# Smaller fixed edge buckets per node block, with an overflow region in the record scratch and a conditional loop that folds overflow edges in before the main aggregation

A Trainium2 kernel in raw Bass, reviewed for correctness before it was run.

## The reference

~~~python
import numpy as np
import jax
import jax.numpy as jnp
def _softmax(x, axis=-1):
    return jax.nn.softmax(x, axis=axis)
def _gelu(x):
    return jax.nn.gelu(x, approximate=True)
def _silu(x):
    return jax.nn.silu(x)
def _sigmoid(x):
    return jax.nn.sigmoid(x)
def _layernorm(x, axis=-1, eps=1e-05):
    m = jnp.mean(x, axis=axis, keepdims=True)
    v = jnp.var(x, axis=axis, keepdims=True)
    return (x - m) / jnp.sqrt(v + eps)
def _scatter_add(tgt, idx, src, axis=0):
    return tgt.at[idx].add(src)
def _segment_sum(src, seg, n):
    return jax.ops.segment_sum(src, seg, n)
kernel_name = 'mk_gnn_ffn_d1_gnn_r32_0b92a2'
def setup_inputs(seed: int=0):
    np.random.seed(seed)
    _w = jnp.asarray
    def _rec_inputs():
        import jax
        import jax.numpy as jnp
        _gk = jax.random.key(seed)
        x = -0.0002117 + 1 * jax.random.normal(jax.random.fold_in(_gk, 1), (3125, 256), jnp.float32)
        src = jax.random.randint(jax.random.fold_in(_gk, 2), (50000,), 0, 3125, jnp.int32)
        dst = jnp.minimum((3125 * jax.random.uniform(jax.random.fold_in(_gk, 3), (50000,)) ** 2.0).astype(jnp.int32), 99999)
        _o = jnp.argsort(dst, stable=True)
        src = src[_o]
        dst = dst[_o]
        edge_weight = jax.random.uniform(jax.random.fold_in(_gk, 12), (50000,), jnp.float32, 0.0, 1)
        return (x, src, dst, edge_weight)
    x, src, dst, edge_weight = _rec_inputs()
    def _L0_gnn_setup():
        import jax, jax.numpy as jnp
        import numpy as np
        N_NODES = 3125
        N_EDGES = 100000
        D_IN = 256
        D_OUT = 256
        key = jax.random.key(seed)
        k1, k2, k3, k4, k5 = jax.random.split(key, 5)
        x = jax.random.normal(k1, (N_NODES, D_IN), dtype=jnp.float32)
        edge_row = jax.random.randint(k2, (N_EDGES,), 0, N_NODES, dtype=jnp.int32)
        edge_col = jax.random.randint(k3, (N_EDGES,), 0, N_NODES, dtype=jnp.int32)
        edge_val = jax.random.uniform(k4, (N_EDGES,), dtype=jnp.float32)
        limit = 1.414 * np.sqrt(6.0 / (D_IN + D_OUT))
        weight = jax.random.uniform(k5, (D_IN, D_OUT), dtype=jnp.float32, minval=-limit, maxval=limit)
        b = jnp.zeros((D_OUT,), dtype=jnp.float32)
        return {'x': x, 'edge_row': edge_row, 'edge_col': edge_col, 'edge_val': edge_val, 'weight': weight, 'b': b}
    _L0_gnn_all = _L0_gnn_setup()
    _L0_gnn_in = {k: v for k, v in _L0_gnn_all.items() if k in ('weight', 'b')}
    del _L0_gnn_all
    def _L0_ffn_setup():
        import jax, jax.numpy as jnp
        import numpy as np
        NUM_EXPERTS = 8
        TOP_K = 2
        B, S, D = (8, 256, 256)
        def _moe(tokens, router_w, w1, b1, w2, b2):
            N = tokens.shape[0]
            E = router_w.shape[0]
            logits = tokens.astype(jnp.float32) @ router_w.astype(jnp.float32).T
            probs = jax.nn.softmax(logits, axis=-1)
            rw, re = jax.lax.top_k(probs, TOP_K)
            if TOP_K > 1:
                rw = rw / jnp.maximum(rw.sum(-1, keepdims=True), 1e-12)
            rw = rw.astype(tokens.dtype)
            combine = jnp.zeros((N, E), tokens.dtype).at[jnp.arange(N)[:, None], re].set(rw)
            out = tokens
            for e in range(E):
                h = jax.nn.gelu(tokens @ w1[e] + b1[e], approximate=False)
                y = h @ w2[e] + b2[e]
                out = out + combine[:, e:e + 1] * y
            return out
        key = jax.random.key(seed)
        ks = jax.random.split(key, 4)
        scale = 1.0 / np.sqrt(D).astype(np.float32)
        return {'input_embeddings': jax.random.normal(ks[0], (B, S, D), jnp.float32), 'router_w': jax.random.normal(ks[1], (NUM_EXPERTS, D), jnp.float32) * scale, 'w1': jax.random.normal(ks[2], (NUM_EXPERTS, D, D), jnp.float32) * scale, 'b1': jnp.zeros((NUM_EXPERTS, D), jnp.float32), 'w2': jax.random.normal(ks[3], (NUM_EXPERTS, D, D), jnp.float32) * scale, 'b2': jnp.zeros((NUM_EXPERTS, D), jnp.float32)}
    _L0_ffn_all = _L0_ffn_setup()
    _L0_ffn_in = {k: v for k, v in _L0_ffn_all.items() if k in ('router_w', 'w1', 'b1', 'w2', 'b2')}
    del _L0_ffn_all
    return {'x': x, 'src': src, 'dst': dst, 'edge_weight': edge_weight, 'L0_gnn_weight': _L0_gnn_in['weight'], 'L0_gnn_b': _L0_gnn_in['b'], 'L0_ffn_router_w': _L0_ffn_in['router_w'], 'L0_ffn_w1': _L0_ffn_in['w1'], 'L0_ffn_b1': _L0_ffn_in['b1'], 'L0_ffn_w2': _L0_ffn_in['w2'], 'L0_ffn_b2': _L0_ffn_in['b2']}
def reference(x, src, dst, edge_weight, L0_gnn_weight, L0_gnn_b, L0_ffn_router_w, L0_ffn_w1, L0_ffn_b1, L0_ffn_w2, L0_ffn_b2):
    import jax
    import jax.numpy as jnp
    def _L0_gnn_ref(x, edge_row, edge_col, edge_val, weight, b):
        import jax, jax.numpy as jnp
        import numpy as np
        N_NODES = 3125
        N_EDGES = 100000
        D_IN = 256
        D_OUT = 256
        h = jnp.matmul(x, weight)
        msgs = edge_val[:, None] * h[edge_col]
        out = jax.ops.segment_sum(msgs, edge_row, num_segments=N_NODES)
        return out + b
    def _L0_ffn_ref(input_embeddings, router_w, w1, b1, w2, b2):
        import jax, jax.numpy as jnp
        import numpy as np
        NUM_EXPERTS = 8
        TOP_K = 2
        B, S, D = (8, 256, 256)
        def _moe(tokens, router_w, w1, b1, w2, b2):
            N = tokens.shape[0]
            E = router_w.shape[0]
            logits = tokens.astype(jnp.float32) @ router_w.astype(jnp.float32).T
            probs = jax.nn.softmax(logits, axis=-1)
            rw, re = jax.lax.top_k(probs, TOP_K)
            if TOP_K > 1:
                rw = rw / jnp.maximum(rw.sum(-1, keepdims=True), 1e-12)
            rw = rw.astype(tokens.dtype)
            combine = jnp.zeros((N, E), tokens.dtype).at[jnp.arange(N)[:, None], re].set(rw)
            out = tokens
            for e in range(E):
                h = jax.nn.gelu(tokens @ w1[e] + b1[e], approximate=False)
                y = h @ w2[e] + b2[e]
                out = out + combine[:, e:e + 1] * y
            return out
        b, s, d = input_embeddings.shape
        tokens = input_embeddings.reshape(b * s, d)
        return _moe(tokens, router_w, w1, b1, w2, b2).reshape(b, s, d)
    x = x + _L0_gnn_ref(_layernorm(x, axis=-1), src, dst, edge_weight, L0_gnn_weight, L0_gnn_b)
    x = x + _L0_ffn_ref(_layernorm(x, axis=-1)[None], L0_ffn_router_w, L0_ffn_w1, L0_ffn_b1, L0_ffn_w2, L0_ffn_b2)[0]
    return x
_drawn_inputs = setup_inputs
def setup_inputs(seed=0):
    import zlib
    import numpy as np
    out = dict(_drawn_inputs(seed))
    spreads = {'L0_gnn_b': (0.0, 0.1), 'L0_ffn_b1': (0.0, 0.701), 'L0_ffn_b2': (0.0, 0.476)}
    factors = {}
    for name, (base, spread) in spreads.items():
        noise = np.random.default_rng([zlib.crc32(name.encode()), seed]).standard_normal(out[name].shape)
        drawn = base * np.exp(spread * noise) if base else spread * noise
        out[name] = jnp.asarray(drawn.astype(out[name].dtype))
    for name, factor in factors.items():
        out[name] = (out[name] * factor).astype(out[name].dtype)
    return out
~~~

## The kernel before

This version passed the check below.

~~~python
import concourse.bass as bass
from concourse import mybir
from contextlib import ExitStack
def build_gnn_moe(nc, x, src, dst, edge_weight, gnn_w, gnn_b, router_w, w1, b1, w2, b2,
                  out, rec_dram, h_dram):
    fp32 = mybir.dt.float32
    i32 = mybir.dt.int32
    u32 = mybir.dt.uint32
    u8 = mybir.dt.uint8
    ALU = mybir.AluOpType
    ACT = mybir.ActivationFunctionType
    AX = mybir.AxisListType
    P = 128
    N, D = x.shape
    E = src.shape[0]
    NE = router_w.shape[0]
    KC = D // P
    NB = 25
    BN = N // NB
    EC = -(-E // P)
    EL = E - (P - 1) * EC
    CH = 17
    CAP = CH * P
    LB = -(-N // P)
    LR = N - (LB - 1) * P
    MAGIC = 12582912.0
    with ExitStack() as ctx:
        def sb(name, shape, dt=fp32):
            return ctx.enter_context(nc.sbuf_tensor(name, shape, dt))
        def pb(name, shape, dt=fp32):
            return ctx.enter_context(nc.psum_tensor(name, shape, dt))
        def sem(name):
            return ctx.enter_context(nc.semaphore(name))
        ident = sb("ident", [P, P])
        lower = sb("lower", [P, P])
        ones = sb("ones", [P, P])
        iota_row = sb("iota_row", [P, P])
        src_i = sb("src_i", [P, EC], i32)
        dst_i = sb("dst_i", [P, EC], i32)
        ew = sb("ew", [P, EC])
        srcf = sb("srcf", [P, EC])
        blk = sb("blk", [P, EC])
        onehot = sb("onehot", [P, NB, EC])
        rank = sb("rank", [P, 2, EC])
        posf = sb("posf", [P, EC])
        pos = sb("pos", [P, EC], i32)
        rec = sb("rec", [P, EC, 4])
        rowcnt = sb("rowcnt", [P, NB])
        rowbase = sb("rowbase", [P, NB])
        blkbase = sb("blkbase", [P, NB])
        xt = sb("xt", [P, LB, D])
        xpb = sb("xpb", [P, NB, D])
        gw = sb("gw", [P, KC, D])
        gb_row = sb("gb_row", [1, D])
        gb = sb("gb", [P, D])
        rw_n = sb("rw_n", [NE, D])
        rwT = sb("rwT", [P, KC, NE])
        w1s = sb("w1s", [P, NE, KC, D])
        w2s = sb("w2s", [P, NE, KC, D])
        b1n = sb("b1n", [NE * KC, P])
        b1T = sb("b1T", [P, NE * KC])
        b2s = sb("b2s", [NE, D])
        st = sb("st", [P, 2, 6])
        mv = sb("mv", [P, 2, 2])
        rstd = sb("rstd", [P, 2, 1])
        tmp1 = sb("tmp1", [P, 2, 1])
        stx = sb("stx", [P, LB, 6])
        mvx = sb("mvx", [P, LB, 2])
        varx = sb("varx", [P, LB])
        meanx = sb("meanx", [P, LB])
        rsx = sb("rsx", [P, LB])
        tmpx = sb("tmpx", [P, LB])
        ones_e = rec[:, :, 3]
        xh = sb("xh", [P, 2, D])
        xhT = sb("xhT", [P, 2, KC, P])
        hs = sb("hs", [P, 2, D])
        recb = sb("recb", [P, 2, CH * 4])
        S = sb("S", [P, 2, CH, P])
        G = sb("G", [P, CH, D])
        zero = G[:, :, :].rearrange("p c d -> p (c d)")[:, 0:NB * CH * 4]
        x1 = sb("x1", [P, 2, D])
        x2 = sb("x2", [P, 2, D])
        x2T = sb("x2T", [P, 2, KC, P])
        acc = sb("acc", [P, 2, D])
        hT = sb("hT", [P, 2, KC, P])
        sm = sb("sm", [P, 2, 64])
        lg = sb("lg", [P, 2, NE])
        idx8 = sb("idx8", [P, 2, 8], u32)
        combT = sb("combT", [NE, 2, P])
        pagg = [pb(f"pagg{i}", [P, 512]) for i in range(2)]
        ptr = pb("ptr", [P, 512])
        pmisc = pb("pmisc", [P, 512])
        ph = [pb(f"ph{i}", [P, 512]) for i in range(2)]
        py = [pb(f"py{i}", [P, 512]) for i in range(2)]
        s_turn = sem("s_turn")
        s_edges = sem("s_edges")
        s_x = sem("s_x")
        s_xpb = sem("s_xpb")
        s_w = sem("s_w")
        s_pool0 = sem("s_pool0")
        s_const = sem("s_const")
        s_ms = sem("s_ms")
        s_zero = sem("s_zero")
        s_dve = sem("s_dve")
        s_cnt = sem("s_cnt")
        s_base = sem("s_base")
        s_pos = sem("s_pos")
        s_scat = sem("s_scat")
        s_setT = sem("s_setT")
        s_setC = sem("s_setC")
        s_xh = sem("s_xh")
        s_xhT = sem("s_xhT")
        s_xhTc = sem("s_xhTc")
        s_hp = sem("s_hp")
        s_hc = sem("s_hc")
        s_hst = [sem(f"s_hst{i}") for i in range(2)]
        s_xpbready = sem("s_xpbready")
        s_rec = [sem(f"s_rec{i}") for i in range(2)]
        s_G = [sem(f"s_G{i}") for i in range(CH)]
        s_S = sem("s_S")
        s_mm = sem("s_mm")
        s_x1 = sem("s_x1")
        s_x2 = sem("s_x2")
        s_x2T = sem("s_x2T")
        s_x2Tc = sem("s_x2Tc")
        s_lg = sem("s_lg")
        s_mx = sem("s_mx")
        s_lgc = sem("s_lgc")
        s_ex = sem("s_ex")
        s_comb = sem("s_comb")
        s_cT = sem("s_cT")
        s_cTc = sem("s_cTc")
        s_yb = sem("s_yb")
        s_h1 = sem("s_h1")
        s_gelu = sem("s_gelu")
        s_y = sem("s_y")
        s_yacc = sem("s_yacc")
        s_out = [sem(f"s_out{i}") for i in range(2)]
        block = ctx.enter_context(nc.Block())
        def pairs(eng, body, first=0, last=NB):
            b = first
            while b < 2 or b % 2:
                body(b, b % 2)
                b += 1
            turns = (last - b) // 2
            if turns:
                with eng.Fori(0, turns) as i:
                    body(i * 2 + b, 0)
                    body(i * 2 + (b + 1), 1)
            b += 2 * turns
            if b < last:
                body(b, 0)
        def apart(eng):
            eng.sem_inc(s_turn, 1)
        def wait(eng, s, n):
            if not isinstance(n, int) or n > 0:
                eng.wait_ge(s, n)
        class Chain:
            def __init__(self, eng):
                self.eng, self.base, self.n = eng, 0, 0
            def __call__(self, ins):
                self.n += 1
                ins.then_inc(s_dve, 1)
                self.eng.wait_ge(s_dve, self.base + self.n)
        @block.sync
        def _(sp):
            for tile, dram in ((src_i, src), (dst_i, dst), (ew, edge_weight)):
                if tile is src_i:
                    sp.wait_ge(s_ms, 3)
                sp.dma_start(tile[0:P - 1, :], dram[0:(P - 1) * EC].rearrange("(p f) -> p f", f=EC)).then_inc(s_edges, 16)
                sp.dma_start(tile[P - 1:P, 0:EL], dram[(P - 1) * EC:E].rearrange("(p f) -> p f", p=1)).then_inc(s_edges, 16)
            sp.wait_ge(s_ms, 5)
            sp.dma_start(xt[:, 0:LB - 1, :], x[0:(LB - 1) * P, :].rearrange("(b p) d -> p b d", p=P)).then_inc(s_x, 16)
            sp.dma_start(xt[0:LR, LB - 1, :], x[(LB - 1) * P:N, :]).then_inc(s_x, 16)
            sp.dma_start(gw[:, :, :], gnn_w.rearrange("(c k) n -> k c n", k=P)).then_inc(s_w, 16)
            sp.dma_start(gb_row[:, :], gnn_b.rearrange("(a n) -> a n", a=1)).then_inc(s_w, 16)
            sp.dma_start(rw_n[:, :], router_w).then_inc(s_w, 16)
            sp.dma_start(b1n[:, :], b1.rearrange("e (c k) -> (e c) k", k=P)).then_inc(s_w, 16)
            sp.dma_start(b2s[:, :], b2).then_inc(s_w, 16)
            sp.dma_start(w1s[:, :, :, :].rearrange("k e c n -> k (e c) n"), w1.rearrange("e (c k) n -> k (e c) n", k=P)).then_inc(s_w, 16)
            sp.dma_start(w2s[:, :, :, :].rearrange("k e c n -> k (e c) n"), w2.rearrange("e (c k) n -> k (e c) n", k=P)).then_inc(s_w, 16)
            sp.dma_start(xpb[0:BN, :, :], x.rearrange("(b p) d -> p b d", p=BN)).then_inc(s_xpb, 16)
            def store_h(b, q):
                sp.wait_ge(s_hc, b + 1)
                sp.dma_start(h_dram[bass.ds(b * P, P), :], hs[:, q, :]).then_inc(s_hst[q], 16)
            pairs(sp, store_h, last=LB)
            sp.wait_ge(s_scat, 16 * EC)
            def load_rec(b, q):
                wait(sp, s_mm, CH * (b - 1))
                sp.dma_start(recb[:, q, :], rec_dram[bass.ds(b * CAP, CAP), :].rearrange("(p c) w -> p (c w)", p=P))\
                  .then_inc(s_rec[q], 16)
            def store_out(b, q):
                sp.wait_ge(s_yacc, (NE + 1) * (b + 1))
                sp.dma_start(out[bass.ds(b * BN, BN), :], acc[0:BN, q, :]).then_inc(s_out[q], 16)
            load_rec(0, 0)
            load_rec(1, 1)
            def step(b, q):
                store_out(b - 2, q)
                load_rec(b, q)
            def step(b, q):
                load_rec(b, q)
                if isinstance(b, int) and b - 3 < 0:
                    return
                store_out(b - 3, 1 - q)
            step(2, 0)
            pairs(sp, step, first=3)
            for b in range(NB - 3, NB):
                store_out(b, b % 2)
            sp.wait_ge(s_out[0], 16 * ((NB + 1) // 2))
            sp.wait_ge(s_out[1], 16 * (NB // 2))
        @block.gpsimd
        def _(pool):
            pool.memset(dst_i[:, :], 0).then_inc(s_ms, 1)
            pool.memset(ew[:, :], 0.0).then_inc(s_ms, 1)
            pool.memset(src_i[:, :], N).then_inc(s_ms, 1)
            pool.memset(xt[:, LB - 1, :], 0.0).then_inc(s_ms, 1)
            pool.memset(xpb[:, :, :], 0.0).then_inc(s_ms, 1)
            pool.memset(ident[:, :], 0.0).then_inc(s_pool0, 1)
            pool.memset(ones[:, :], 1.0).then_inc(s_pool0, 1)
            pool.memset(zero, 0.0).then_inc(s_pool0, 1)
            pool.iota(iota_row[:, :], pattern=[[1, P]], base=0, channel_multiplier=0,
                      allow_small_or_imprecise_dtypes=True).then_inc(s_pool0, 1)
            pool.wait_ge(s_pool0, 4)
            pool.affine_select(out=ident[:, :], in_=ident[:, :], compare_op=ALU.not_equal, fill=1.0,
                               base=0, pattern=[[-1, P]], channel_multiplier=1).then_inc(s_const, 1)
            pool.affine_select(out=lower[:, :], in_=ones[:, :], compare_op=ALU.is_gt, fill=0.0,
                               base=0, pattern=[[1, P]], channel_multiplier=-1).then_inc(s_const, 1)
            pool.dma_start(rec_dram.rearrange("(p r) w -> p (r w)", p=P), zero).then_inc(s_zero, 16)
            pool.wait_ge(s_zero, 16)
            pool.wait_ge(s_pos, 1)
            for f in range(EC):
                n = P if f < EL else P - 1
                pool.indirect_dma_start(rec_dram[:, :], bass.IndirectOffsetOnAxis(ap=pos[0:n, f:f + 1], axis=0),
                                        rec[0:n, f, :], None).then_inc(s_scat, 16)
            pool.wait_ge(s_hst[0], 16 * ((LB + 1) // 2))
            pool.wait_ge(s_hst[1], 16 * (LB // 2))
            def gather(b, q):
                pool.wait_ge(s_rec[q], ((b - q) * 8 + 16) if isinstance(b, int) else (b - q) * 8 + 16)
                for c in range(CH):
                    if c in (0, CH // 2):
                        wait(pool, s_mm, CH * (b - 1) + (CH // 2 if c == 0 else CH))
                        apart(pool)
                    pool.indirect_dma_start(
                        G[:, c, :], None, h_dram[:, :],
                        bass.IndirectOffsetOnAxis(ap=recb[:, q, 4 * c:4 * c + 1].bitcast(i32), axis=0)).then_inc(s_G[c], 16)
            gather(0, 0)
            pairs(pool, gather, first=1)
        @block.vector
        def _(dve):
            chain = Chain(dve)
            v = nc.vector
            def rsqrt_steps(y, var, t):
                chain(v.tensor_scalar(var, var, 1e-5, None, ALU.add))
                chain(v.tensor_single_scalar(t.bitcast(i32), var.bitcast(i32), 1, ALU.arith_shift_right))
                chain(v.tensor_scalar(y.bitcast(i32), t.bitcast(i32), -1.0, 1597463007.0, ALU.mult, ALU.add))
                for _ in range(3):
                    chain(v.tensor_tensor(t, y, y, ALU.mult))
                    chain(v.scalar_tensor_tensor(t, t, -0.5, var, ALU.mult, ALU.mult))
                    chain(v.scalar_tensor_tensor(y, t, 1.5, y, ALU.add, ALU.mult))
            RS = 12
            dve.wait_ge(s_edges, 96)
            dve.wait_ge(s_const, 2)
            chain(v.tensor_copy(srcf[:, :], src_i[:, :]))
            chain(v.tensor_scalar(posf[:, :], srcf[:, :], 1.0 / BN, -(BN - 1) / (2.0 * BN), ALU.mult, ALU.add))
            chain(v.tensor_scalar(blk[:, :], posf[:, :], MAGIC, MAGIC, ALU.add, ALU.subtract))
            v.scalar_tensor_tensor(rec[:, :, 1], blk[:, :], -float(BN), srcf[:, :], ALU.mult, ALU.add)
            v.tensor_copy(rec[:, :, 0].bitcast(i32), dst_i[:, :])
            v.tensor_copy(rec[:, :, 2], ew[:, :])
            v.memset(ones_e, 1.0)
            for b in range(NB):
                last = v.tensor_scalar(onehot[:, b, :], blk[:, :], float(b), 0.0, ALU.is_equal, ALU.add,
                                       accum_out=rowcnt[:, b:b + 1])
            last.then_inc(s_cnt, 1)
            chain(v.memset(posf[:, :], 0.0))
            dve.wait_ge(s_base, 1)
            for b in range(NB):
                ins = v.tensor_scalar(rowbase[:, b:b + 1], pmisc[:, b:b + 1], float(b * CAP - 1), None, ALU.add)
            chain(ins)
            for b in range(NB):
                chain(v.tensor_tensor_scan(rank[:, b % 2, :], ones_e, onehot[:, b, :], rowbase[:, b:b + 1],
                                           ALU.mult, ALU.add))
                v.copy_predicated(posf[:, :], onehot[:, b, :].bitcast(i32), rank[:, b % 2, :])
            chain(v.memset(st[:, 0, :], 0.0))
            v.tensor_copy(pos[:, :], posf[:, :]).then_inc(s_pos, 1)
            dve.wait_ge(s_x, 32)
            for b in range(LB):
                ins = v.bn_stats(stx[:, b, :], xt[:, b, :])
            chain(ins)
            for b in range(LB):
                ins = v.bn_aggr(mvx[:, b, :], stx[:, b, :])
            chain(ins)
            chain(v.tensor_copy(varx[:, :], mvx[:, :, 1]))
            v.tensor_copy(meanx[:, :], mvx[:, :, 0])
            rsqrt_steps(rsx[:, :], varx[:, :], tmpx[:, :])
            def norm(b, q):
                wait(dve, s_xhT, b - 1)
                v.tensor_scalar(xh[:, q, :], xt[:, b, :], meanx[:, bass.ds(b, 1)], rsx[:, bass.ds(b, 1)], ALU.subtract, ALU.mult)\
                 .then_inc(s_xh, 1)
            pairs(dve, norm, last=LB)
            dve.wait_ge(s_xpb, 16)
            dve.wait_ge(s_setC, 3)
            v.tensor_tensor(xpb[:, :, :], xpb[:, :, :], gb[:, None, :].to_broadcast([P, NB, D]), ALU.add)\
             .then_inc(s_xpbready, 1)
            dve.wait_ge(s_xpbready, 1)
            base1 = chain.n
            PRE, ROUT = 2 + RS, 8
            def select(b, q):
                dve.wait_ge(s_rec[q], (b - q) * 8 + 16)
                wait(dve, s_mm, CH * (b - 1))
                for c in range(CH):
                    v.tensor_scalar(S[:, q, c, :], iota_row[:, :], recb[:, q, 4 * c + 1:4 * c + 2],
                                    recb[:, q, 4 * c + 2:4 * c + 3], ALU.is_equal, ALU.mult).then_inc(s_S, 1)
            def pre(b, q):
                chain.base, chain.n = base1 + (PRE + ROUT) * b, 0
                dve.wait_ge(s_mm, CH * (b + 1))
                v.tensor_tensor(x1[:, q, :], pagg[q][:, 0:D], xpb[:, b, :], ALU.add).then_inc(s_x1, 1)
                dve.wait_ge(s_x1, b + 1)
                chain(v.bn_stats(st[:, q, :], x1[:, q, :]))
                apart(dve)
                chain(v.bn_aggr(mv[:, q, :], st[:, q, :]))
                rsqrt_steps(rstd[:, q, :], mv[:, q, 1:2], tmp1[:, q, :])
                v.tensor_scalar(x2[:, q, :], x1[:, q, :], mv[:, q, 0:1], rstd[:, q, :], ALU.subtract, ALU.mult)\
                 .then_inc(s_x2, 1)
                assert chain.n == PRE
            def route(b, q):
                chain.base, chain.n = base1 + (PRE + ROUT) * b + PRE, 0
                t = sm[:, q, :]
                dve.wait_ge(s_lgc, b + 1)
                v.reduce_max(t[:, 0:1], lg[:, q, :], AX.X, negate=True).then_inc(s_mx, 1)
                wait(dve, s_out[q], (b - q) * 8)
                chain(v.tensor_tensor(acc[:, q, :], x1[:, q, :], x2[:, q, :], ALU.add))
                dve.wait_ge(s_ex, b + 1)
                chain(v.reciprocal(t[:, 1:2], t[:, 2:3]))
                chain(v.tensor_scalar(t[:, 8:16], t[:, 16:24], t[:, 1:2], None, ALU.mult))
                apart(dve)
                chain(v.max(t[:, 24:32], t[:, 8:16]))
                apart(dve)
                v.max_index(idx8[:, q, :], t[:, 24:32], t[:, 8:16])
                chain(v.tensor_scalar(t[:, 3:4], t[:, 24:25], t[:, 25:26], 1e-12, ALU.add, ALU.max))
                v.tensor_copy(t[:, 4:6], idx8[:, q, 0:2])
                chain(v.reciprocal(t[:, 6:7], t[:, 3:4]))
                chain(v.tensor_scalar(t[:, 32:34], t[:, 24:26], t[:, 6:7], None, ALU.mult))
                v.tensor_scalar(t[:, 40:48], iota_row[:, 0:NE], t[:, 4:5], t[:, 32:33], ALU.is_equal, ALU.mult)
                chain(v.tensor_scalar(t[:, 48:56], iota_row[:, 0:NE], t[:, 5:6], t[:, 33:34], ALU.is_equal, ALU.mult))
                v.tensor_tensor(t[:, 56:64], t[:, 40:48], t[:, 48:56], ALU.add).then_inc(s_comb, 1)
                assert chain.n == ROUT, chain.n
            def experts(b, q):
                dve.wait_ge(s_comb, b + 1)
                for e in range(NE):
                    dve.wait_ge(s_y, NE * b + e + 1)
                    wait(dve, s_yacc, (NE + 1) * b + e)
                    v.scalar_tensor_tensor(acc[:, q, :], py[e % 2][:, 0:D], sm[:, q, 56 + e:57 + e], acc[:, q, :],
                                           ALU.mult, ALU.add).then_inc(s_yacc, 1)
                dve.wait_ge(s_yb, b + 1)
                dve.wait_ge(s_yacc, (NE + 1) * b + NE)
                v.tensor_tensor(acc[:, q, :], acc[:, q, :], pmisc[:, 256:512], ALU.add).then_inc(s_yacc, 1)
            select(0, 0)
            select(1, 1)
            pre(0, 0)
            def step(b, q):
                if not (isinstance(b, int) and b == NB - 1):
                    select(b + 1, 1 - q)
                route(b - 1, 1 - q)
                experts(b - 1, 1 - q)
                pre(b, q)
            pairs(dve, step, first=1, last=NB - 1)
            step(NB - 1, (NB - 1) % 2)
            route(NB - 1, (NB - 1) % 2)
            experts(NB - 1, (NB - 1) % 2)
        @block.scalar
        def _(act):
            a = nc.scalar
            act.wait_ge(s_setT, 1)
            a.copy(gb[:, :], ptr[:, 256:512]).then_inc(s_setC, 1)
            a.copy(rwT[:, :, :].rearrange("k c e -> k (c e)"), ptr[:, 64:64 + KC * NE]).then_inc(s_setC, 1)
            a.copy(b1T[:, :], ptr[:, 96:96 + NE * KC]).then_inc(s_setC, 1)
            def h_rows(b, q):
                act.wait_ge(s_xhT, b + 1)
                wait(act, s_hp, b - 1)
                a.copy(xhT[:, q, :, :].rearrange("k c n -> k (c n)"), ph[q][:, 0:KC * P]).then_inc(s_xhTc, 1)
                act.wait_ge(s_hp, b + 1)
                wait(act, s_hst[q], (b - q) * 8)
                a.copy(hs[:, q, :], py[q][:, 0:D]).then_inc(s_hc, 1)
            pairs(act, h_rows, last=LB)
            def ffn(b, q):
                act.wait_ge(s_x2T, b + 1)
                wait(act, s_h1, NE * (b - 1))
                a.copy(x2T[:, q, :, :].rearrange("k c n -> k (c n)"), ptr[:, 0:KC * P]).then_inc(s_x2Tc, 1)
                act.wait_ge(s_lg, b + 1)
                a.copy(lg[:, q, :], pmisc[:, 0:NE]).then_inc(s_lgc, 1)
                act.wait_ge(s_mx, b + 1)
                a.activation(sm[:, q, 16:24], lg[:, q, :], ACT.Exp, bias=sm[:, q, 0:1], scale=1.0,
                             accum_out=sm[:, q, 2:3]).then_inc(s_ex, 1)
                for e in range(NE):
                    act.wait_ge(s_h1, NE * b + e + 1)
                    wait(act, s_y, NE * b + e - 1)
                    for m in range(KC):
                        ins = a.activation(hT[:, e % 2, m, :], ph[e % 2][:, m * P:(m + 1) * P], ACT.Gelu,
                                           bias=b1T[:, e * KC + m:e * KC + m + 1], scale=1.0)
                    ins.then_inc(s_gelu, 1)
                act.wait_ge(s_cT, b + 1)
                a.copy(combT[:, q, :], ptr[0:NE, 256:256 + P]).then_inc(s_cTc, 1)
            pairs(act, ffn)
        @block.tensor
        def _(pe):
            t = nc.tensor
            pe.wait_ge(s_cnt, 1)
            pe.wait_ge(s_const, 2)
            t.matmul(pmisc[:, 0:NB], lhsT=lower[:, :], rhs=rowcnt[:, :], start=True, stop=True).then_inc(s_base, 1)
            pe.wait_ge(s_w, 112)
            t.matmul(ptr[:, 256:512], lhsT=ones[0:1, :], rhs=gb_row[:, :], start=True, stop=True)
            for c in range(KC):
                t.transpose(ptr[:, 64 + c * NE:64 + (c + 1) * NE], rw_n[:, c * P:(c + 1) * P], ident[0:NE, 0:NE])
            t.transpose(ptr[:, 96:96 + NE * KC], b1n[:, :], ident[0:NE * KC, 0:NE * KC]).then_inc(s_setT, 1)
            def h_rows(b, q):
                pe.wait_ge(s_xh, b + 1)
                wait(pe, s_xhTc, b - 1)
                for c in range(KC):
                    ins = t.transpose(ph[q][:, c * P:(c + 1) * P], xh[:, q, c * P:(c + 1) * P], ident[:, :])
                ins.then_inc(s_xhT, 1)
                pe.wait_ge(s_xhTc, b + 1)
                wait(pe, s_hc, b - 1)
                for c in range(KC):
                    ins = t.matmul(py[q][:, 0:D], lhsT=xhT[:, q, c, :], rhs=gw[:, c, :], start=(c == 0), stop=(c == KC - 1))
                ins.then_inc(s_hp, 1)
            pairs(pe, h_rows, last=LB)
            def aggregate(b, q):
                wait(pe, s_x1, b - 1)
                for c in range(CH):
                    pe.wait_ge(s_S, CH * b + c + 1)
                    pe.wait_ge(s_G[c], (b + 1) * 16)
                    t.matmul(pagg[q][:, 0:D], lhsT=S[:, q, c, :], rhs=G[:, c, :], start=(c == 0), stop=(c == CH - 1))\
                     .then_inc(s_mm, 1)
            def ffn(b, q):
                pe.wait_ge(s_x2, b + 1)
                wait(pe, s_x2Tc, b)
                wait(pe, s_cTc, b)
                for c in range(KC):
                    ins = t.transpose(ptr[:, c * P:(c + 1) * P], x2[:, q, c * P:(c + 1) * P], ident[:, :])
                ins.then_inc(s_x2T, 1)
                pe.wait_ge(s_x2Tc, b + 1)
                wait(pe, s_yacc, (NE + 1) * b)
                for c in range(KC):
                    ins = t.matmul(pmisc[:, 0:NE], lhsT=x2T[:, q, c, :], rhs=rwT[:, c, :], start=(c == 0), stop=(c == KC - 1))
                ins.then_inc(s_lg, 1)
                def up(e):
                    wait(pe, s_gelu, NE * b + e - 1)
                    for m in range(KC):
                        for c in range(KC):
                            ins = t.matmul(ph[e % 2][:, m * P:(m + 1) * P], lhsT=w1s[:, e, c, m * P:(m + 1) * P],
                                           rhs=x2T[:, q, c, :], start=(c == 0), stop=(c == KC - 1))
                    ins.then_inc(s_h1, 1)
                def down(e):
                    pe.wait_ge(s_gelu, NE * b + e + 1)
                    if e >= 2:
                        pe.wait_ge(s_yacc, (NE + 1) * b + e - 1)
                    for m in range(KC):
                        ins = t.matmul(py[e % 2][:, 0:D], lhsT=hT[:, e % 2, m, :], rhs=w2s[:, e, m, :],
                                       start=(m == 0), stop=(m == KC - 1))
                    ins.then_inc(s_y, 1)
                up(0)
                for e in range(1, NE):
                    up(e)
                    down(e - 1)
                pe.wait_ge(s_comb, b + 1)
                t.transpose(ptr[0:NE, 256:256 + P], sm[:, q, 56:56 + NE], ident[:, :]).then_inc(s_cT, 1)
                down(NE - 1)
                pe.wait_ge(s_cTc, b + 1)
                t.matmul(pmisc[:, 256:512], lhsT=combT[:, q, :], rhs=b2s[:, :], start=True, stop=True).then_inc(s_yb, 1)
            pe.wait_ge(s_xpbready, 1)
            pe.wait_ge(s_setC, 3)
            aggregate(0, 0)
            def step(b, q):
                aggregate(b, q)
                ffn(b - 1, 1 - q)
            pairs(pe, step, first=1)
            ffn(NB - 1, (NB - 1) % 2)
INPUTS = ["x", "src", "dst", "edge_weight", "L0_gnn_weight", "L0_gnn_b", "L0_ffn_router_w",
          "L0_ffn_w1", "L0_ffn_b1", "L0_ffn_w2", "L0_ffn_b2"]
def kernel(**inputs):
    import numpy as _np
    import concourse.bacc as _bacc
    from concourse import mybir as _mybir
    from concourse.bass_utils import run_bass_kernel_spmd as _run
    nc = _bacc.Bacc("TRN2", target_bir_lowering=False, num_devices=1)
    arrays, args = {}, []
    for name in INPUTS:
        a = _np.ascontiguousarray(inputs[name])
        arrays[f"in_{name}"] = a
        args.append(nc.dram_tensor(f"in_{name}", a.shape, _mybir.dt.from_np(a.dtype), kind="ExternalInput").ap())
    fp32 = _mybir.dt.float32
    out = nc.dram_tensor("out_0", (3125, 256), fp32, kind="ExternalOutput").ap()
    rec = nc.dram_tensor("rec_scratch", (25 * 17 * 128, 4), fp32, kind="Internal").ap()
    h = nc.dram_tensor("h_scratch", (3200, 256), fp32, kind="Internal").ap()
    build_gnn_moe(nc, *args, out, rec, h)
    r = _run(nc, [arrays], core_ids=[0])
    return r.results[0]["out_0"]
~~~

## The change

Each block of 125 nodes gets a fixed bucket of 15 chunks of 128 edges instead of 17, and edges beyond that go to an overflow area at the end of the record scratch. The area is sized so that any distribution of source nodes fits. Block totals from a ones-matmul give each block its number of overflow chunks, a scan gives their start, and the positions of the excess edges are moved there. When there is any overflow, four engines walk the overflow chunks one at a time and add each chunk's weighted sum into the matching block of `xpb` before the ordinary pipeline starts.

~~~diff
--- before.py
+++ after.py
@@ -1,7 +1,12 @@
 import concourse.bass as bass
 from concourse import mybir
 from contextlib import ExitStack
+BLOCKS = 25
+CHUNKS = 15
+def room(edges):
+    cap = CHUNKS * 128
+    return cap, -(-(edges - cap) // 128) + BLOCKS - 1
 def build_gnn_moe(nc, x, src, dst, edge_weight, gnn_w, gnn_b, router_w, w1, b1, w2, b2,
                   out, rec_dram, h_dram):
     fp32 = mybir.dt.float32
     i32 = mybir.dt.int32
@@ -12,16 +17,18 @@
     AX = mybir.AxisListType
     P = 128
     N, D = x.shape
     E = src.shape[0]
+    CAP, OV = room(E)
     NE = router_w.shape[0]
     KC = D // P
-    NB = 25
+    NB = BLOCKS
     BN = N // NB
     EC = -(-E // P)
     EL = E - (P - 1) * EC
-    CH = 17
-    CAP = CH * P
+    CH = CAP // P
+    OV0 = NB * CAP
+    ROWS = (OV0 + OV * P) // P
     LB = -(-N // P)
     LR = N - (LB - 1) * P
     MAGIC = 12582912.0
     with ExitStack() as ctx:
@@ -46,9 +53,18 @@
         pos = sb("pos", [P, EC], i32)
         rec = sb("rec", [P, EC, 4])
         rowcnt = sb("rowcnt", [P, NB])
         rowbase = sb("rowbase", [P, NB])
-        blkbase = sb("blkbase", [P, NB])
+        total = sb("total", [P, NB])
+        ovc = sb("ovc", [P, NB])
+        ovend = sb("ovend", [P, NB])
+        delta = sb("delta", [P, NB])
+        nov = sb("nov", [P, 1], i32)
+        ovf = sb("ovf", [P, EC])
+        ovblk = sb("ovblk", [1, OV])
+        ovblk_i = sb("ovblk_i", [1, OV], i32)
+        ovnum = sb("ovnum", [1, OV])
+        recov = sb("recov", [P, 4])
         xt = sb("xt", [P, LB, D])
         xpb = sb("xpb", [P, NB, D])
         gw = sb("gw", [P, KC, D])
         gb_row = sb("gb_row", [1, D])
@@ -76,9 +92,9 @@
         hs = sb("hs", [P, 2, D])
         recb = sb("recb", [P, 2, CH * 4])
         S = sb("S", [P, 2, CH, P])
         G = sb("G", [P, CH, D])
-        zero = G[:, :, :].rearrange("p c d -> p (c d)")[:, 0:NB * CH * 4]
+        zero = G[:, :, :].rearrange("p c d -> p (c d)")[:, 0:ROWS * 4]
         x1 = sb("x1", [P, 2, D])
         x2 = sb("x2", [P, 2, D])
         x2T = sb("x2T", [P, 2, KC, P])
         acc = sb("acc", [P, 2, D])
@@ -92,8 +108,9 @@
         pmisc = pb("pmisc", [P, 512])
         ph = [pb(f"ph{i}", [P, 512]) for i in range(2)]
         py = [pb(f"py{i}", [P, 512]) for i in range(2)]
         s_turn = sem("s_turn")
+        s_fix = sem("s_fix")
         s_edges = sem("s_edges")
         s_x = sem("s_x")
         s_xpb = sem("s_xpb")
         s_w = sem("s_w")
@@ -114,8 +131,14 @@
         s_hp = sem("s_hp")
         s_hc = sem("s_hc")
         s_hst = [sem(f"s_hst{i}") for i in range(2)]
         s_xpbready = sem("s_xpbready")
+        s_nov = sem("s_nov")
+        s_ovrec = sem("s_ovrec")
+        s_ovS = sem("s_ovS")
+        s_ovG = sem("s_ovG")
+        s_ovmm = sem("s_ovmm")
+        s_ovadd = sem("s_ovadd")
         s_rec = [sem(f"s_rec{i}") for i in range(2)]
         s_G = [sem(f"s_G{i}") for i in range(CH)]
         s_S = sem("s_S")
         s_mm = sem("s_mm")
@@ -184,8 +207,14 @@
                 sp.wait_ge(s_hc, b + 1)
                 sp.dma_start(h_dram[bass.ds(b * P, P), :], hs[:, q, :]).then_inc(s_hst[q], 16)
             pairs(sp, store_h, last=LB)
             sp.wait_ge(s_scat, 16 * EC)
+            sp.wait_ge(s_nov, 1)
+            with sp.If(sp.value_load(nov[0:1, 0:1], min_val=0, max_val=OV) > 0):
+                sp.dma_start(recov[:, :], rec_dram[bass.ds(OV0, P), :]).then_inc(s_ovrec, 16)
+                with sp.Fori(1, OV) as j:
+                    sp.wait_ge(s_ovadd, j)
+                    sp.dma_start(recov[:, :], rec_dram[bass.ds(j * P + OV0, P), :]).then_inc(s_ovrec, 16)
             def load_rec(b, q):
                 wait(sp, s_mm, CH * (b - 1))
                 sp.dma_start(recb[:, q, :], rec_dram[bass.ds(b * CAP, CAP), :].rearrange("(p c) w -> p (c w)", p=P))\
                   .then_inc(s_rec[q], 16)
@@ -219,9 +248,11 @@
             pool.memset(ones[:, :], 1.0).then_inc(s_pool0, 1)
             pool.memset(zero, 0.0).then_inc(s_pool0, 1)
             pool.iota(iota_row[:, :], pattern=[[1, P]], base=0, channel_multiplier=0,
                       allow_small_or_imprecise_dtypes=True).then_inc(s_pool0, 1)
-            pool.wait_ge(s_pool0, 4)
+            pool.iota(ovnum[:, :], pattern=[[1, OV]], base=0, channel_multiplier=0,
+                      allow_small_or_imprecise_dtypes=True).then_inc(s_pool0, 1)
+            pool.wait_ge(s_pool0, 5)
             pool.affine_select(out=ident[:, :], in_=ident[:, :], compare_op=ALU.not_equal, fill=1.0,
                                base=0, pattern=[[-1, P]], channel_multiplier=1).then_inc(s_const, 1)
             pool.affine_select(out=lower[:, :], in_=ones[:, :], compare_op=ALU.is_gt, fill=0.0,
                                base=0, pattern=[[1, P]], channel_multiplier=-1).then_inc(s_const, 1)
@@ -233,8 +264,19 @@
                 pool.indirect_dma_start(rec_dram[:, :], bass.IndirectOffsetOnAxis(ap=pos[0:n, f:f + 1], axis=0),
                                         rec[0:n, f, :], None).then_inc(s_scat, 16)
             pool.wait_ge(s_hst[0], 16 * ((LB + 1) // 2))
             pool.wait_ge(s_hst[1], 16 * (LB // 2))
+            pool.wait_ge(s_nov, 1)
+            with pool.If(pool.value_load(nov[0:1, 0:1], min_val=0, max_val=OV) > 0):
+                with pool.Fori(0, OV) as j:
+                    pool.wait_ge(s_ovrec, j * 16 + 16)
+                    apart(pool)
+                    pool.indirect_dma_start(
+                        G[:, 0, :], None, h_dram[:, :],
+                        bass.IndirectOffsetOnAxis(ap=recov[:, 0:1].bitcast(i32), axis=0)).then_inc(s_ovG, 16)
+                    pool.wait_ge(s_ovmm, j + 1)
+                    apart(pool)
+                pool.wait_ge(s_ovmm, OV)
             def gather(b, q):
                 pool.wait_ge(s_rec[q], ((b - q) * 8 + 16) if isinstance(b, int) else (b - q) * 8 + 16)
                 for c in range(CH):
                     if c in (0, CH // 2):
@@ -274,14 +316,40 @@
             chain(v.memset(posf[:, :], 0.0))
             dve.wait_ge(s_base, 1)
             for b in range(NB):
                 ins = v.tensor_scalar(rowbase[:, b:b + 1], pmisc[:, b:b + 1], float(b * CAP - 1), None, ALU.add)
-            chain(ins)
+            v.tensor_scalar(total[:, :], pmisc[:, 32:32 + NB], float(-CAP), 0.0, ALU.add, ALU.max)
+            chain(v.tensor_copy(delta[:, :], pmisc[:, 32:32 + NB]))
+            chain(v.tensor_scalar(ovc[:, :], total[:, :], 1.0 / P, 0.5 - 0.5 / P, ALU.mult, ALU.add))
+            chain(v.tensor_scalar(ovc[:, :], ovc[:, :], MAGIC, MAGIC, ALU.add, ALU.subtract))
+            chain(v.tensor_tensor_scan(ovend[:, :], ones[:, 0:NB], ovc[:, :], 0.0, ALU.mult, ALU.add))
+            v.tensor_copy(nov[:, :], ovend[:, NB - 1:NB]).then_inc(s_nov, 1)
             for b in range(NB):
                 chain(v.tensor_tensor_scan(rank[:, b % 2, :], ones_e, onehot[:, b, :], rowbase[:, b:b + 1],
                                            ALU.mult, ALU.add))
                 v.copy_predicated(posf[:, :], onehot[:, b, :].bitcast(i32), rank[:, b % 2, :])
             chain(v.memset(st[:, 0, :], 0.0))
+            dve.wait_ge(s_nov, 1)
+            chain_before = chain.n
+            with dve.If(dve.value_load(nov[0:1, 0:1], min_val=0, max_val=OV) > 0):
+                n = [0]
+                def fix(ins):
+                    n[0] += 1
+                    ins.then_inc(s_fix, 1)
+                    dve.wait_ge(s_fix, n[0])
+                fix(v.tensor_tensor(delta[:, :], ovend[:, :], ovc[:, :], ALU.subtract))
+                fix(v.tensor_scalar(delta[:, :], delta[:, :], float(P), float(OV0 - CAP), ALU.mult, ALU.add))
+                fix(v.scalar_tensor_tensor(delta[:, :], iota_row[:, 0:NB], float(-CAP), delta[:, :], ALU.mult, ALU.add))
+                fix(v.memset(ovf[:, :], 0.0))
+                for b in range(NB):
+                    fix(v.scalar_tensor_tensor(ovf[:, :], onehot[:, b, :], delta[:, b:b + 1], ovf[:, :], ALU.mult, ALU.add))
+                fix(v.scalar_tensor_tensor(rank[:, 0, :], blk[:, :], float(-CAP), posf[:, :], ALU.mult, ALU.add))
+                fix(v.scalar_tensor_tensor(rank[:, 1, :], rank[:, 0, :], float(CAP), ovf[:, :], ALU.is_ge, ALU.mult))
+                fix(v.tensor_tensor(posf[:, :], posf[:, :], rank[:, 1, :], ALU.add))
+                fix(v.memset(ovblk[:, :], 0.0))
+                for b in range(NB - 1):
+                    fix(v.scalar_tensor_tensor(ovblk[:, :], ovnum[:, :], ovend[0:1, b:b + 1], ovblk[:, :], ALU.is_ge, ALU.add))
+                fix(v.tensor_copy(ovblk_i[:, :], ovblk[:, :]))
             v.tensor_copy(pos[:, :], posf[:, :]).then_inc(s_pos, 1)
             dve.wait_ge(s_x, 32)
             for b in range(LB):
                 ins = v.bn_stats(stx[:, b, :], xt[:, b, :])
@@ -301,8 +369,19 @@
             dve.wait_ge(s_setC, 3)
             v.tensor_tensor(xpb[:, :, :], xpb[:, :, :], gb[:, None, :].to_broadcast([P, NB, D]), ALU.add)\
              .then_inc(s_xpbready, 1)
             dve.wait_ge(s_xpbready, 1)
+            with dve.If(dve.value_load(nov[0:1, 0:1], min_val=0, max_val=OV) > 0):
+                with dve.Fori(0, OV) as j:
+                    dve.wait_ge(s_ovrec, j * 16 + 16)
+                    v.tensor_scalar(S[:, 0, 0, :], iota_row[:, :], recov[:, 1:2], recov[:, 2:3], ALU.is_equal, ALU.mult)\
+                     .then_inc(s_ovS, 1)
+                    dve.wait_ge(s_ovmm, j + 1)
+                    ob = dve.value_load(ovblk_i[0:1, bass.ds(j, 1)], min_val=0, max_val=NB - 1)
+                    v.tensor_tensor(xpb[:, bass.ds(ob, 1), :].rearrange("p a d -> p (a d)"), pmisc[:, 0:D],
+                                    xpb[:, bass.ds(ob, 1), :].rearrange("p a d -> p (a d)"), ALU.add).then_inc(s_ovadd, 1)
+                    dve.wait_ge(s_ovadd, j + 1)
+                dve.wait_ge(s_ovadd, OV)
             base1 = chain.n
             PRE, ROUT = 2 + RS, 8
             def select(b, q):
                 dve.wait_ge(s_rec[q], (b - q) * 8 + 16)
@@ -405,9 +484,10 @@
         def _(pe):
             t = nc.tensor
             pe.wait_ge(s_cnt, 1)
             pe.wait_ge(s_const, 2)
-            t.matmul(pmisc[:, 0:NB], lhsT=lower[:, :], rhs=rowcnt[:, :], start=True, stop=True).then_inc(s_base, 1)
+            t.matmul(pmisc[:, 0:NB], lhsT=lower[:, :], rhs=rowcnt[:, :], start=True, stop=True)
+            t.matmul(pmisc[:, 32:32 + NB], lhsT=ones[:, :], rhs=rowcnt[:, :], start=True, stop=True).then_inc(s_base, 1)
             pe.wait_ge(s_w, 112)
             t.matmul(ptr[:, 256:512], lhsT=ones[0:1, :], rhs=gb_row[:, :], start=True, stop=True)
             for c in range(KC):
                 t.transpose(ptr[:, 64 + c * NE:64 + (c + 1) * NE], rw_n[:, c * P:(c + 1) * P], ident[0:NE, 0:NE])
@@ -468,8 +548,16 @@
                 pe.wait_ge(s_cTc, b + 1)
                 t.matmul(pmisc[:, 256:512], lhsT=combT[:, q, :], rhs=b2s[:, :], start=True, stop=True).then_inc(s_yb, 1)
             pe.wait_ge(s_xpbready, 1)
             pe.wait_ge(s_setC, 3)
+            pe.wait_ge(s_nov, 1)
+            with pe.If(pe.value_load(nov[0:1, 0:1], min_val=0, max_val=OV) > 0):
+                with pe.Fori(0, OV) as j:
+                    pe.wait_ge(s_ovS, j + 1)
+                    pe.wait_ge(s_ovG, j * 16 + 16)
+                    t.matmul(pmisc[:, 0:D], lhsT=S[:, 0, 0, :], rhs=G[:, 0, :], start=True, stop=True).then_inc(s_ovmm, 1)
+                    pe.wait_ge(s_ovadd, j + 1)
+                pe.wait_ge(s_ovadd, OV)
             aggregate(0, 0)
             def step(b, q):
                 aggregate(b, q)
                 ffn(b - 1, 1 - q)
@@ -489,9 +577,10 @@
         arrays[f"in_{name}"] = a
         args.append(nc.dram_tensor(f"in_{name}", a.shape, _mybir.dt.from_np(a.dtype), kind="ExternalInput").ap())
     fp32 = _mybir.dt.float32
     out = nc.dram_tensor("out_0", (3125, 256), fp32, kind="ExternalOutput").ap()
-    rec = nc.dram_tensor("rec_scratch", (25 * 17 * 128, 4), fp32, kind="Internal").ap()
+    cap, beyond = room(arrays["in_src"].shape[0])
+    rec = nc.dram_tensor("rec_scratch", (BLOCKS * cap + beyond * 128, 4), fp32, kind="Internal").ap()
     h = nc.dram_tensor("h_scratch", (3200, 256), fp32, kind="Internal").ap()
     build_gnn_moe(nc, *args, out, rec, h)
     r = _run(nc, [arrays], core_ids=[0])
     return r.results[0]["out_0"]
~~~

## The check

The check is the build for the chip, then a run in the instruction-level simulator with its race detector on. The run must end, and the outputs must be finite and agree with the reference within bounds. The ways it can end:

A. it passes
B. a data race: two accesses to the same memory (SBUF, PSUM or DRAM) that nothing orders, a PSUM bank conflict among them
C. a semaphore race: a wait that different increments can meet, or an increment or clear that is not ordered with a wait and can change what the wait sees
D. deadlock or hang: instructions wait on each other for ever, whether the build finds the cycle, the simulator stops, or the run times out
E. NaN or inf turns up in an output or on the way
F. wrong values: finite, but they differ from the reference by more than the check allows
G. a read of memory that was never written or still holds another tile's data, or an access out of bounds
H. the build refuses the kernel: no space, an operand or instruction that the hardware rules do not allow, or a check of the builder such as low-precision accumulation
I. the chip stops the program with an error

## The review, before the run

**Sizes.** For E = 50000, CAP is 1920. OV is ceil(48080/128) + 24 = 400, OV0 is 48000 and ROWS is 775. `zero` takes 3100 of G's 3840 floats per partition, and the DRAM scratch has 99200 rows. The last overflow read, `j * P + OV0` at j = 399, ends exactly at 99200. SBUF sums to about 209.8 KB per partition plus small padding, under the about 208 KiB that the Trainium skill's SBUF page leaves after descriptor scratch. It fits, though tightly.

**The branch is taken.** The mean is 2000 edges per block against 1920, so nearly every block overflows. The loop always runs 400 trips, not `nov` trips.

**Positions.**
- `ovc` rounds total/128 + 0.49609. Totals 0, 1, 128 and 129 give 0, 1, 1 and 2, which is the ceiling.
- `delta` is start·128 + OV0 − CAP − b·CAP. A record at b·CAP + r therefore moves to OV0 + start·128 + (r − CAP), unique and in range.
- All values are exact in fp32.
- Padding edges have blk = 25, no onehot, and are not scattered.
- `ovblk` counts the ends at or below j, so it is 0 to 24. Unused chunks read zeroed records: gather row 0, weight 0, and a zero added to block 24.

**Totals in PSUM.** Two matmuls share `pmisc` at columns 0:25 and 32:57. The second `start=True` clears bits, not data, as the skill's PSUM page says. Neither accumulates. `s_base` sits on the second, and PE finishes in order. The next PE write to `pmisc` follows `s_xpbready`, after DVE's reads.

**DVE order.** The unsignalled `rowbase` and `total` writes precede the chained `delta` copy on one in-order engine. Every step inside the first If waits on `s_fix`, a counter separate from `s_dve`, so the branch cannot shift the Chain values. `rank` is reused only after the chained memset that follows the last predicated copy. `ones`, `iota_row` and `ovnum` are all covered by `pool.wait_ge(s_pool0, 5)` followed by `s_const`.

**Overflow loop, trip j.**
- `recov`: SP rewrites it after `s_ovadd >= j`. That implies matmul j−1, hence gather j−1 and the S build, so both readers are done.
- `S[:, 0, 0, :]`: DVE waited for `s_ovmm` in the previous trip.
- `G[:, 0, :]`: the pool waits `s_ovmm, j + 1` before the next gather, and `s_zero` covers the earlier use as a zero source.
- `pmisc`: PE waits `s_ovadd, j + 1` before the next matmul.
- `xpb`: only DVE touches it, with a wait after each add.
- `h_dram`: both `s_hst` waits come before the pool's If.
- Counts close: `s_ovrec` and `s_ovG` reach 6400; `s_ovS`, `s_ovmm` and `s_ovadd` reach 400. Each has one producer, and no two DMAs on one semaphore are in flight together.

**Deadlock.** SP finishes `store_h` and then needs `s_scat`. From other engines, the pool's scatter needs only `s_pos`, which DVE gives before `norm`. All four engines then enter the loop in a consistent order, and all read the same `nov` after `s_nov`.

**Main loop with CH = 15.** The gather split is 7 and 15, with waits `CH*(b-1)+7` and `CH*(b-1)+15`. `recb`, `S` and `s_mm` all scale with CH. Before `gather(0, 0)` the pool waits for `s_ovmm` = 400. `select(0, 0)` follows DVE's own final wait.

**Numerics.** Only the order of summation changes. A top-2 flip at a near tie is unlikely.

**Least trusted place.** `dve.value_load(ovblk_i[0:1, bass.ds(j, 1)], ...)` is a register load from a register-held address, straight after a register-valued wait, and its result indexes `xpb`. The earlier kernel shows no such load, and no `value_load` or `If` on PE, Pool or SP. If the builder dislikes one of these forms, the build stops. The addresses and ordering themselves are right.

Chances: A 76%, B 4%, C 2%, D 4%, E 1%, F 3%, G 2%, H 7%, I 1%.

Forecast: A

## The result

The version passed the check.

## Which parts matter

Each of these was run through the same check:

- the change without its part at lines 278 to 305 (from `chain(ins)`) of the kernel before: failed with a data race ("RaceCondition: Single-core race (core 0) / WRITE(rec_scratch) without proper synchronization with prior op WRITE(rec_scratch) that updates s_scat to 32, but this WRITE only waited on s_scat >= 0. Both are SDMA packets (numbered per (queue, engine) ring, over the whole run, in the order their producers registered them): prior is packet #2 on SWDGE queue 0 (qPoolDynamic) engine 0; current is packet #8 on SWDGE queue 0 (qPoolDynamic) engine 15: different SDMA engines of one queue, and nothing but a waited semaphore orders packets across engines. Remedy: wai")
- the change without its part at lines 409 to 493 (from `t.matmul(pmisc[:, 0:NB], lhsT=lower[:, :], rhs=rowcnt[:, :], start=Tru`) of the kernel before: was refused by the build ("IndexError: For AP AP { tensor: Py(0x7f3905d48f40), offset: Int(0), ap: BoxedI64Pairs([[4, 54400], [1, 4]]), const_val: None, runtime_checks: RuntimeChecks(None), dep_tracking_offset: None }, index DynSlice(start=RuntimeValue(val=BinaryOp(left=RuntimeValue(val=BinaryOp(left=RuntimeValue(val=RegisterHandles(handles=(RegisterHandle(name="SP_SP___fori_121_i_snap_124", engine=SP),)), min_val=1, max_val=399, guaranteed_mod_val=0, out_of_modulus=1), right=RuntimeValue(val=128, min_val=128, max_val=128, guaranteed_mod_val=0, out_of_modulus=128), op=mult), min_v")

## Why

The change holds for three reasons: the scatter positions stay unique, the scratch has room for them, and the overflow loop hands each buffer on in one fixed order.

**Scatter positions.** The scatters in `for f in range(EC):` go out with no wait between them. Only distinct row numbers keep their writes to `rec_dram` apart.

The first run with a part left out shows this. It dropped the vector engine's work on the totals, the remap under `dve.If` and the vector engine's overflow loop, and kept CAP at 1920. An edge of rank r ≥ 1920 in block b then keeps row b·1920 + r, which, for a block before the last, lies beyond its own bucket, from block b+1's first row on. The run stopped on two unordered writes of `rec_scratch`.

That collision needs a bucket to exceed 1920 on the checked inputs. So `nov` was above zero in the passing version, and the conditional path really ran.

With the part in, `delta` is start·128 + 48000 − 1920 − b·1920. Rank 1920 lands on 48000 + start·128, the first row of that block's own overflow chunks. The ceiling in `ovc` and the scan into `ovend` keep those chunk ranges disjoint. Writing `ALU.is_gt` for `ALU.is_ge` in the `rank[:, 1, :]` step would leave rank 1920 on the next block's row 0, the same kind of collision (not run).

**Room in DRAM.** The second run left out a part that includes the new `rec_scratch` size. The refused access pattern has 54400 rows, which is 25·17·128. SP's index runs to j = 399, so its last read ends at 48000 + 400·128 = 99200. The new declaration, `BLOCKS * cap + beyond * 128`, gives exactly 99200. This build check covers the whole range of the register, not only the trips that hold data.

**The overflow loop.** One ring of semaphores carries each trip.
- SP refills `recov` only after `sp.wait_ge(s_ovadd, j)`. The add of trip j−1 follows its matmul, which follows both the gather and the build of `S` that read `recov`. A wait on `j - 1` would let the refill overtake those readers (not run).
- The same line keeps one load in flight on `s_ovrec`, so `j * 16 + 16` cannot be met by a mixture of two loads.
- The vector engine builds the next `S[:, 0, 0, :]` only after `dve.wait_ge(s_ovadd, j + 1)`, and the next matmul needs that build. `pmisc` is therefore read before it is overwritten.
- For block 0, `gather` skips its `s_mm` wait. `pool.wait_ge(s_ovmm, j + 1)` on the last trip, repeated by `pool.wait_ge(s_ovmm, OV)`, protects `G[:, 0, :]`. Dropping both would let the first gather overwrite rows that the last overflow matmul still reads (not run).

**Counters.** Steps inside the vector engine's first `If` count on `s_fix`. Had they counted on `s_dve` through `chain`, later waits would include them even when the branch is skipped, and would hang on inputs without overflow. The checked inputs take the branch and would not have shown it (not run).

**Not settled.** The second run was refused on the scratch size, so it says nothing about the tensor engine's ones-matmul and loop in the same part. No wait in the loop was removed alone; some are implied by others and may be redundant. Inputs with no overflow, and inputs that crowd one block, were not run.

## On a chip

The simulator pass does not show the cost: once the branch is taken, the loop makes 400 trips however few hold data, and the load and the gather of each trip run one after the other. At the roughly 2 µs fixed cost per DMA that the Trainium skill's "DMA: Bandwidth & Descriptors" gives, that is on the order of 1.6 ms, an estimate from that page and the code and not a measurement. How register loads such as `ob`, straight after a wait, behave on the chip rests on nothing shown.

## The review in hindsight

The forecast was right. The deciding step was the arithmetic that sends a record to "OV0 + start·128 + (r − CAP), unique and in range", together with the count that the last overflow read "ends exactly at 99200". The two runs with parts left out failed on those two points, scatter uniqueness and scratch size.

The review also inferred from the mean of 2000 edges against 1920 that the branch is taken, and the collision in the first run confirms that overflow exists.

One gap is real. The review called the positions unique without saying why it matters: no wait separates the scatters, so uniqueness is their only protection against a race. It named `dve.value_load(ovblk_i[0:1, bass.ds(j, 1)], ...)` as the least trusted place. The build accepted it and the run passed, but no run tested it alone.

## What to carry to other kernels

When fixed buckets shrink and the excess is sent elsewhere, check that the destination rows of unordered scatters stay distinct, with the first excess rank worked out in numbers. A colliding row there is a write race, as the run without the remap showed. Check also that every declaration of the scratch grows with the layout, up to the last index a loop register can hold: the build refused the old size on that range.
